# A change to a kernel

A Trainium2 kernel in raw Bass. Each change is traced through the code before it is run; then its result is given, and at the end why.

## The inputs

From the reference program:

~~~python
kernel_name = 'mk_seq_preln_d1_jaxref_r4_021d00'
~~~

The reference program's inputs, by name, type and shape:

~~~text
L0_attn_x: float32 [4, 2048, 256]
L0_attn_w_qkv: float32 [768, 256]
L0_attn_b_qkv: float32 [768]
L0_attn_w_o: float32 [256, 256]
L0_attn_b_o: float32 [256]
L0_ffn_w_gate: float32 [8, 256]
L0_ffn_w1: float32 [8, 256, 128]
L0_ffn_w2: float32 [8, 128, 256]
L0_ffn_w3: float32 [8, 256, 128]
L0_ffn_sw1: float32 [256, 256]
L0_ffn_sw2: float32 [256, 256]
L0_ffn_sw3: float32 [256, 256]
L0_ffn_expert_bias: float32 [8]
~~~

## The kernel

This version passes the check below. Parts that the changes do not touch are left out, as marked.

~~~python
from contextlib import ExitStack, nullcontext
import concourse.bass as bass
from concourse import mybir
F32, BF16, I32 = mybir.dt.float32, mybir.dt.bfloat16, mybir.dt.int32
ALU, ACT, AX = mybir.AluOpType, mybir.ActivationFunctionType, mybir.AxisListType
ds = bass.ds
B, L, D, H = 4, 2048, 256, 16
C = D // H
P = 128
TOK = B * L
TILES = TOK // P
GT = 4
GN = GT * P
GROUPS = TOK // GN
GPB = L // GN
DH = D // P
KT = L // P
HEADS = B * H
HPH = P // C
HID, NE, NG = 128, 8, 4
# ... lines 21 to 26 left out
NORM_UP = 1.02
def bcast(ap, pos, n):
    ap = ap.unsqueeze(pos)
    shape = list(ap.shape)
    shape[pos] = n
    return ap.broadcast_to(shape)
def wait_apart(eng, count, value, mark):
    eng.wait_ge(count, value)
    eng.sem_inc(mark, 1)
def flat(ap):
    return ap.rearrange("p a d -> p (a d)")
def qkv_stage(nc, sb, sem, ps, m):
# ... lines 39 to 45 stand in the diff
        vst = sb(ctx, "vst", [P, 2, H, GT, C], F32)
# ... lines 47 to 54 stand in the diff
        bn, aggr, veps_ready, rstd_ready, xln_ready = (sem("a_bn"), sem("a_aggr"), sem("a_veps_ready"), sem("a_rstd_ready"),
# ... lines 56 to 70 stand in the diff
            def load_x(b):
                for c in range(GPB):
                    sp.dma_start(m.x[:, ds((b * GPB + c) * GT, GT), :], m.xg[ds(b * GPB + c, 1)].rearrange("o p t d -> p (o t) d")).then_inc(x_ld, 16)
            def store_qk(b):
                for c in range(GPB):
                    for j in range(4):
                        wait_apart(sp, split_ready, b * (GPB * 4) + (c * 4 + j + 3), mark)
# ... lines 78 to 84 stand in the diff
                    sp.dma_start(m.v_dram[:, ds(b * H, H), c * GT * C:(c + 1) * GT * C],
                                 vst[:, c % 2, :, :, :].rearrange("p h t c -> p h (t c)")).then_inc(stored[c % 2], 16)
            load_x(0)
            with sp.Fori(0, B - 1) as b:
                wait_apart(sp, x_ld, b * (16 * GPB) + 16 * GPB, mark)
                load_x(b + 1)
                store_qk(b)
            store_qk(B - 1)
            for u in range(2):
                sp.wait_ge(stored[u], 96 * (GROUPS // 2 + 1))
            sp.wait_ge(fin, 4)
            for b in range(B):
                sp.dma_start(m.kmax_dram[b * H:(b + 1) * H, :].rearrange("(j h) n -> h j n", j=2), krow[:, :, :]).then_inc(k_stored, 16)
            sp.wait_ge(k_stored, 16 * B)
        @block.gpsimd
        def _(pool):
            def norm(g, c):
                wait_apart(pool, aggr, g + 1, mark)
                nc.gpsimd.tensor_scalar(veps[:, :], mv[:, c % 2, :, 1], EPS, None, ALU.add).then_inc(veps_ready, 1)
                pool.wait_ge(veps_ready, g + 1)
                nc.gpsimd.tensor_tensor(m.rstd1[:, ds(g * GT, GT)], veps[:, :], m.mhalf[:, 0:GT], ALU.pow).then_inc(rstd_ready, 1)
# ... lines 106 to 117 stand in the diff
                    g = b * GPB + c
                    if not (last and c == GPB - 1):
                        norm(g + 1, (c + 1) % GPB)
                    project(g, b, c)
# ... lines 122 to 133 stand in the diff
                    last = nc.vector.bn_stats(st6[:, c % 2, t, :], flat(m.x[:, ds(g * GT + t, 1), :]))
                last.then_inc(bn, 1)
                wait_apart(dve, bn, g + 1, mark)
                for t in range(GT):
                    last = nc.vector.bn_aggr(mv[:, c % 2, t, :], st6[:, c % 2, t, :])
# ... lines 139 to 186 stand in the diff
            dve.wait_ge(fin, 4)
# ... lines 188 to 255 stand in the diff
def attention_stage(nc, sb_of, sem_of, ps, m, exact):
    run = "_exact" if exact else ""
    def sem(name):
        return sem_of(name + run)
    def sb(ctx, name, shape, dt):
        return sb_of(ctx, name + run, shape, dt)
    def when_needed(eng):
# ... lines 263 to 267 left out
    STEPS = 4 * KT
    slot = [s % 3 for s in range(STEPS - 1)] + [1]
    back_to = [next(d for d in range(1, STEPS) if slot[(s - d) % STEPS] == slot[s]) for s in range(STEPS)]
    with ExitStack() as ctx:
# ... lines 272 to 274 left out
        vst = sb(ctx, "vst_b", [P, 2, KT * C], F32)
# ... lines 276 to 286 left out
        setup, mark = sem("b_setup"), sem("b_mark")
# ... lines 288 to 296 left out
        else:
            kept, fin, worst_turned = sem("b_kept"), sem("b_fin"), sem("b_worst_turned")
# ... lines 299 to 302 left out
        block = ctx.enter_context(nc.Block())
        @block.sync
        def _(sp):
            def load(n, u):
                row = 0
                for s, times in Q_GROUPS:
                    src = m.scr[0][s, ds(n * C, C), :]
                    sp.dma_start(qs[u][row:row + times * C, :], bcast(src, 0, times) if times > 1 else src).then_inc(qk_ld[u], 16)
                    row += times * C
                row = 0
                for s, parts in K_RUNS:
                    sp.dma_start(ks[u][row:row + parts * C, :], m.scr[1][s:s + parts, ds(n * C, C), :]).then_inc(qk_ld[u], 16)
                    row += parts * C
                sp.dma_start(vst[:, u, :], m.v_dram[:, ds(n, 1), :].rearrange("p o c -> p (o c)")).then_inc(v_ld[u], 16)
                if not exact:
                    sp.dma_start(qs[u][SR:SR + 1, :], m.qn_dram[ds(n, 1), :]).then_inc(qk_ld[u], 16)
                    sp.dma_start(ks[u][SR:SR + 1, :], m.kmax_dram[ds(n, 1), :]).then_inc(qk_ld[u], 16)
            def put_shift(n, u):
                if exact:
                    wait_apart(sp, shift_ready, n + 1, mark)
                    for a in range(2):
                        sp.dma_start(qs[u][SR + a:SR + a + 1, :], shift[:, u, a, :]).then_inc(shift_ld[u], 16)
            def store(n, u):
                wait_apart(sp, hd_done, n + 1, mark)
                for j in range(4):
                    sp.dma_start(m.heads_dram[ds(n * C, C), j * 512:(j + 1) * 512],
                                 hout[32 * j + C:32 * (j + 1), u, :]).then_inc(hd_stored[u], 16)
            def turn(i, first):
                for u in range(2):
                    put_shift(2 * i + (u - 2), u)
                    wait_apart(sp, sc_done, i * STEPS + (u - 1) * 2 * KT, mark)
                    load(2 * i + u, u)
                    if not (first and u == 0):
                        store(2 * i + (u - 3), 1 - u)
# ... lines 337 to 352 left out
        def _(pool):
            def stage_v(i, u):
                wait_apart(pool, v_ld[u], i * 16 + 16, mark)
                nc.gpsimd.tensor_copy(vs[:, u, :, C:2 * C], vst[:, u, :].rearrange("p (t c) -> p t c", c=C)).then_inc(v_staged, 1)
            with when_needed(pool):
                nc.gpsimd.memset(vs[:, :, :, 0:C], 1.0).then_inc(setup, 1)
                for u in range(2):
                    stage_v(0, u)
                with pool.Fori(1, PAIRS) as i:
                    for u in range(2):
                        wait_apart(pool, pv_done, i * (2 * KT) + (u - 1) * KT + PS, mark)
                        stage_v(i, u)
        @block.vector
        def _(dve):
# ... lines 367 to 393 left out
            def pair(i, last):
                for u in range(2):
                    n = 2 * i + u
                    if exact and not (last and u == 1):
                        row_max(n + 1, i + u, 1 - u)
                    finish(n, i, u)
            with when_needed(dve):
                for count, free in ((pv_done, PS), (o_evac, 2), (hd_stored[0], 64), (hd_stored[1], 64)):
                    dve.sem_inc(count, free)
                if exact:
                    for u in range(2):
                        nc.vector.memset(ks[u][SR:stack, :], 1.0).then_inc(setup, 1)
                    for count, free in ((mx_red, 1), (shift_ld[0], 32), (shift_ld[1], 32)):
                        dve.sem_inc(count, free)
# ... lines 408 to 412 left out
            if not exact:
                dve.wait_ge(kept, HEADS)
                nc.vector.reduce_max(worst[:, :], rcmax[:, :], AX.X).then_inc(fin, 1)
                dve.wait_ge(worst_turned, 1)
                nc.vector.reduce_max(verdict[:, 0:1], sc[0][0:1, 0, 0:P], AX.X).then_inc(fin, 1)
                dve.wait_ge(fin, 2)
                nc.vector.tensor_scalar(verdict[:, 1:2], verdict[:, 0:1], 1.0 / LEAST_SUM, None, ALU.is_le).then_inc(fin, 1)
                dve.wait_ge(fin, 3)
                nc.vector.tensor_scalar(m.flag[:, :], verdict[:, 1:2], -1.0, 1.0, ALU.mult, ALU.add).then_inc(fin, 1)
                dve.wait_ge(fin, 4)
        @block.scalar
        def _(act):
            with when_needed(act):
                with act.Fori(0, PAIRS) as i:
                    for s in range(STEPS):
                        if s % 2 == 0:
                            act.wait_ge(pv_done, i * (2 * KT) + s // 2 + 1)
                        act.wait_ge(sc_done, i * STEPS + s + 1)
                        half = s % 2
                        nc.scalar.activation(probs[:, s // 2 % PS, half * (L // 2):(half + 1) * (L // 2)], sc[slot[s]],
                                             ACT.Exp, scale=SCALE).then_inc(exp_done, 1)
        @block.tensor
        def _(pe):
            def max_scores(n, i, u):
# ... lines 437 to 444 left out
                nc.tensor.transpose(ob[u][0:KT, 0:P], rowmax[:, :], m.ident[:, :]).then_inc(rowT, 1)
                pe.wait_ge(shift_ld[u], i * 32 + 64)
                pe.wait_ge(shift_ready, n + 1)
            def scores(i, s, first):
                i, s, first = (i, s, first) if s < STEPS else (i + 1, s - STEPS, False)
                u, kt, half = s // (2 * KT), s // 2 % KT, s % 2
# ... lines 451 to 471 left out
            def pair(i, first, last):
                for t in range(2 * KT):
                    for s in (2 * t + 3, 2 * t + 4):
                        if not (last and s >= STEPS):
                            scores(i, s, first)
                    values(i, t // KT, t % KT)
            with when_needed(pe):
# ... lines 479 to 482 left out
                with pe.Fori(1, PAIRS - 1) as i:
                    pair(i, False, False)
                pair(PAIRS - 1, False, True)
            if not exact:
                pe.wait_ge(fin, 1)
                nc.tensor.transpose(sc[0][0:1, 0, 0:P], worst[:, :], m.ident[:, :]).then_inc(worst_turned, 1)
def dense_stage(nc, sb, sem, ps, m):
    with ExitStack() as ctx:
        hT = sb(ctx, "hT", [P, 2, DH, GN], F32)
# ... lines 492 to 498 stand in the diff
        th = sb(ctx, "th", [P, DH, GN], F32)
        gT = sb(ctx, "gT", [P, DH, GN], F32)
        y = sb(ctx, "y", [P, 2, GT, D], F32)
        hT_ld0, hT_ld1, xb_ready, ln1_ready, t1_ready = sem("c_hT_ld0"), sem("c_hT_ld1"), sem("c_xb_ready"), sem("c_ln1_ready"), sem("c_t1_ready")
        pj_done, x1_ready = sem("c_pj_done"), sem("c_x1_ready")
        bn, aggr, veps_ready, rstd_ready, xf_ready = (sem("c_bn"), sem("c_aggr"), sem("c_veps_ready"), sem("c_rstd_ready"),
                                                      sem("c_xf_ready"))
        ftr_done, fT_ready, lg_done, lg_evac = sem("c_ftr_done"), sem("c_fT_ready"), sem("c_lg_done"), sem("c_lg_evac")
        ab_done, th_ready, sg_ready, g_ready = sem("c_ab_done"), sem("c_th_ready"), sem("c_sg_ready"), sem("c_g_ready")
# ... lines 508 to 529 stand in the diff
            def load_heads(b, c):
                sp.dma_start(hT[:, c % 2, :, :], m.heads_dram[ds(b * D, D), c * GN:(c + 1) * GN]
                             .rearrange("(k p) n -> p k n", p=P)).then_inc(hT_ld[c % 2], 16)
            def store_out(g, u):
                wait_apart(sp, y_ready, g + 2, mark)
                sp.dma_start(m.og[ds(g, 1)].rearrange("o p t d -> p (o t) d"), y[:, u, :, :]).then_inc(stored, 16)
                wait_apart(sp, stored, g * 16 + 48, mark)
            def batch(b, last):
                for c in range(GPB):
                    if not (last and c >= GPB - 2):
                        wait_apart(sp, pj_done, b * GPB + (c + 2), mark)
                        load_heads(b + (c + 2) // GPB, (c + 2) % GPB)
                    store_out(b * GPB + c, c % 2)
            load_heads(0, 0)
            load_heads(0, 1)
            with sp.Fori(0, B - 1) as b:
                batch(b, False)
# ... lines 547 to 554 stand in the diff
                    g = b * GPB + c
                    pool.wait_ge(x1_ready, g + 1)
                    nc.gpsimd.tensor_tensor(xb[:, :, :], m.x[:, ds(g * GT, GT), :], bcast(m.bo[:, :], 1, GT), ALU.add).then_inc(xb_ready, 1)
                    wait_apart(pool, aggr, g + 1, mark)
                    nc.gpsimd.tensor_scalar(veps[:, :], mv[:, c % 2, :, 1], EPS, None, ALU.add).then_inc(veps_ready, 1)
                    pool.wait_ge(veps_ready, g + 1)
                    nc.gpsimd.tensor_tensor(m.rstd2[:, ds(g * GT, GT)], veps[:, :], m.mhalf[:, 0:GT], ALU.pow).then_inc(rstd_ready, 1)
# ... lines 562 to 574 stand in the diff
            with act.Fori(0, GROUPS) as g:
                feed(g, None)
        @block.vector
        def _(dve):
            nc.vector.tensor_scalar(m.sw2h[:, :, :], m.sw2[:, :, :], 0.5, None, ALU.mult).then_inc(half_ready, 1)
            def join(g, u):
                for t in range(GT):
                    last = nc.vector.tensor_scalar(t1[:, t, :], flat(m.x[:, ds(g * GT + t, 1), :]),
# ... lines 583 to 586 left out
                nc.vector.tensor_tensor(t1[:, :, :], t1[:, :, :], xb[:, :, :], ALU.add).then_inc(t1_ready, 1)
                dve.wait_ge(t1_ready, g + 1)
                dve.wait_ge(pj_done, g + 2)
                nc.vector.tensor_tensor(m.x[:, ds(g * GT, GT), :], t1[:, :, :], pj, ALU.add).then_inc(x1_ready, 1)
                wait_apart(dve, x1_ready, g + 2, mark)
                for t in range(GT):
                    last = nc.vector.bn_stats(st6[:, t, :], flat(m.x[:, ds(g * GT + t, 1), :]))
                last.then_inc(bn, 1)
                wait_apart(dve, bn, g + 1, mark)
                for t in range(GT):
                    last = nc.vector.bn_aggr(mv[:, u, t, :], st6[:, t, :])
                last.then_inc(aggr, 1)
                dve.wait_ge(aggr, g + 1)
                nc.vector.tensor_copy(m.stat2[:, ds(g * GT, GT), :], mv[:, u, :, :]).then_inc(kept, 1)
# ... lines 601 to 610 stand in the diff
                                                   op0=ALU.add, op1=ALU.mult).then_inc(sg_ready, 1)
                    dve.wait_ge(sg_ready, g * DH + k + 1)
                    if k == 0:
# ... lines 614 to 641 stand in the diff
                            last = nc.tensor.matmul(ab[h][:, o, :], w[:, k, h * P:(h + 1) * P], fT[:, k, :], start=(k == 0), stop=(k == DH - 1))
                    last.then_inc(ab_done, 1)
                pe.wait_ge(y_ready, g + 1)
                for t in range(GT):
# ... lines 646 to 658 stand in the diff
    QT = 2
    STEPS = TILES // QT
    BIG = 3.0e38
    with ExitStack() as ctx:
        w1 = sb(ctx, "w1", [P, DH, NE, HID], F32)
        w3 = sb(ctx, "w3", [P, DH, NE, HID], F32)
        w2 = sb(ctx, "w2", [P, NE, D], F32)
# ... lines 666 to 668 left out
        rest = RT * JE * 3 // 2
# ... lines 670 to 703 left out
        ab = ps[0:NE, 0:2, :]
# ... lines 705 to 711 left out
        block = ctx.enter_context(nc.Block())
        @block.sync
        def _(sp):
            for dst, src in ((w1, m.w1_dram), (w3, m.w3_dram)):
                for k in range(DH):
                    sp.dma_start(dst[:, k, :, :], src[:, k * P:(k + 1) * P, :].rearrange("e p h -> p e h")).then_inc(w_ld, 16)
            sp.dma_start(w2[:, :, :], m.w2_dram.rearrange("e p d -> p e d")).then_inc(w_ld, 16)
            sp.dma_start(rows[:, :], m.out_rows).then_inc(rows_ld, 16)
            sp.wait_ge(arow_ready, 1)
            for u in range(2):
                sp.dma_start(a2[u * JE:(u + 1) * JE, :], arow[:, :].rearrange("j (e h) -> j e h", h=HID)).then_inc(a_ld, 16)
            sp.wait_ge(final_ready, 1)
            sp.dma_start(m.out_rows, final[:, :]).then_inc(out_st, 16)
            sp.wait_ge(out_st, 16)
        @block.gpsimd
        def _(pool):
            nc.gpsimd.memset(ad[:, :, :], 0.0).then_inc(tabs_ready, 1)
            pool.wait_ge(ohw_ready, 1)
            quarter = RT // 4
            for i in range(4):
                s = slice(i * quarter, (i + 1) * quarter)
                nc.gpsimd.tensor_tensor(ohw[:, s, :, :], bcast(ohkw[:, :, :, :].rearrange("p t k e -> p (t k) e")[:, s, :], 3, NE),
                                        bcast(span[:, s, :], 2, NE), ALU.mult).then_inc(ohw_ready, 1)
        @block.scalar
        def _(act):
            act.wait_ge(shifted, 1)
            nc.scalar.activation(s8[0][:, :, :], s8[0][:, :, :], ACT.Exp).then_inc(exped, 1)
            with act.Fori(0, STEPS // 2) as i:
                for u in range(2):
                    q = 2 * i + u
                    act.wait_ge(oh_tr, q + 1)
                    act.wait_ge(a_done, q + 1)
                    nc.scalar.copy(ohT[:, u, :, :].rearrange("p t n -> p (t n)"), trb[u][:, 0:QT * P]).then_inc(ohT_ready, 1)
                    act.wait_ge(z_ready, q + 1)
                    act.wait_ge(sil_ready, q + 1)
                    nc.scalar.activation(th[:, u, :, :], z[:, u, :, :], ACT.Tanh, scale=0.5).then_inc(th_ready, 1)
        @block.vector
        def _(dve):
            for count, free in ((a_done, 2), (sil_ready, 2), (sum_done, 2), (z_ready, 0), (ohT_ready, 2)):
                if free:
                    dve.sem_inc(count, free)
# ... lines 753 to 759 left out
            lg = m.logits[:, :, :]
# ... lines 761 to 769 left out
            biased = s8[2]
# ... lines 771 to 824 left out
            with dve.Fori(0, STEPS // 2) as i:
                for u in range(2):
                    q = 2 * i + u
                    dve.wait_ge(a_done, q + 3)
                    V.tensor_tensor(z[:, u, :, :], ab2[u].rearrange("p (r h) -> p r h", h=HID),
                                    bcast(m.flatwk(wk, q), 2, HID), ALU.mult).then_inc(z_ready, 1)
                    dve.wait_ge(th_ready, q + 1)
                    dve.wait_ge(sum_done, q + 1)
                    V.scalar_tensor_tensor(out=sil[:, u, :, :], in0=th[:, u, :, :], scalar=1.0, in1=z[:, u, :, :],
                                           op0=ALU.add, op1=ALU.mult).then_inc(sil_ready, 1)
            dve.wait_ge(g_done, 1)
            V.tensor_tensor(hT[:, :, :], gb.rearrange("p j e -> p e j"), bT[:, :, :], ALU.mult).then_inc(h_ready, 1)
            dve.wait_ge(rows_ld, 16)
            dve.wait_ge(o_done, 1)
            V.tensor_tensor(final[:, :], rows[:, :], ob, ALU.add).then_inc(final_ready, 1)
        @block.tensor
        def _(pe):
# ... lines 842 to 896 left out
def preln_attention_moe(nc, x, w_qkvT, b_qk, b_v, w_oT, b_o, w_gateT, w1, w2, w3, sw1T, sw2T, sw3T, expert_bias,
                        ident, headsum, iota, upto, rowno, out):
    m = Memory()
    with ExitStack() as outer:
        def sb(ctx, name, shape, dt):
            return ctx.enter_context(nc.sbuf_tensor(name, shape, dt))
        def sem(name):
            return outer.enter_context(nc.semaphore(name))
        outer_sb = lambda name, shape, dt: sb(outer, name, shape, dt)
        ps = outer.enter_context(nc.psum_tensor("ps", [P, 8, 512], F32))
# ... lines 907 to 912 left out
        m.wqkv = outer_sb("wqkv", [P, DH, 3 * D], F32)
# ... lines 914 to 916 left out
        m.sw2h = m.wqkv[:, :, 0:D]
        m.sw3 = outer_sb("sw3", [P, DH, D], F32)
        m.wg = outer_sb("wg", [P, DH, NE], F32)
        m.bqk = outer_sb("bqk", [P, 4], F32)
        m.bv = outer_sb("bv", [P, D], F32)
        m.bo = outer_sb("bo", [P, D], F32)
        m.ebias = outer_sb("ebias", [P, NE], F32)
        m.ident = outer_sb("ident", [P, P], F32)
        m.identb = outer_sb("identb", [P, P], BF16)
        headsum_f = outer_sb("headsum_f", [P, HPH], F32)
        m.headsum = outer_sb("headsum", [P, HPH], BF16)
# ... lines 928 to 933 stand in the diff
        m.flag = outer_sb("flag", [1, 1], I32)
        m.scr = [nc.dram_tensor(f"{n}_parts", [3, B * D, L], BF16, kind="Internal").ap() for n in ("q", "k")]
        m.qn_dram = nc.dram_tensor("q_norms", [B * H, L], BF16, kind="Internal").ap()
        m.kmax_dram = nc.dram_tensor("k_largest", [B * H, L], BF16, kind="Internal").ap()
        m.v_dram = nc.dram_tensor("v", [P, B * H, KT * C], F32, kind="Internal").ap()
        m.heads_dram = nc.dram_tensor("heads", [B * D, L], F32, kind="Internal").ap()
# ... lines 940 to 958 left out
        with nc.Block() as block:
            @block.sync
            def _(sp):
                for dst, src in m.loads:
                    sp.dma_start(dst, src).then_inc(w_ld, 16)
            @block.vector
            def _(dve):
# ... lines 966 to 971 stand in the diff
                dve.wait_ge(fill, 1)
        qkv_stage(nc, sb, sem, ps, m)
        attention_stage(nc, sb, sem, ps, m, exact=False)
        attention_stage(nc, sb, sem, ps, m, exact=True)
        dense_stage(nc, sb, sem, ps, m)
        routed_stage(nc, sb, sem, ps, m)
def kernel(**inputs):
# ... lines 979 to 983 left out
    turned = lambda name: np.ascontiguousarray(whole[name].T)
# ... lines 985 to 1004 left out
~~~

## The check

Each version is built for the chip and then run in the instruction-level simulator with its race detector on. The run must end, and the outputs must be finite and agree with the reference within bounds. A version can fail by a data race, a semaphore race, a deadlock, NaN or inf, wrong values, a read of memory that it has not written, or a refusal by the build. The simulator fills memory that was never written with NaN and refuses most reads of bytes that still belong to an earlier tile. The race detector takes semaphore waits and drains, with what follows from them, as order. Queue order serves between TensorE's matmuls and transposes, except in the row-tile case below; on another engine it does not order a compute instruction's write after an earlier compute instruction's read, whatever the distance. It also counts as data races, when nothing orders them, two engines on one PSUM bank and 32-partition quadrant, reads included; two matmuls from different row tiles of one tiling mode into one bank and quadrant; and two Pool instructions in which different Q7 cores both read or both write the same 16 partitions, the cores being counted from each operand's start partition. A wait on an engine's compute instruction covers its earlier compute instructions. Most reads of SBUF or PSUM bytes last written under another tensor's name are refused, padding included.

## Change 1, to the kernel above

~~~diff
--- before.py
+++ after.py
@@ -39,7 +39,7 @@
     with ExitStack() as ctx:
         xln = sb(ctx, "xln", [P, 2, GT, D], F32)
         xT = sb(ctx, "xT", [P, 2, DH, GN], F32)
-        r = sb(ctx, "r", [P, 2, GN], F32)
+        r = sb(ctx, "r", [P, 4, GN], F32)
         r1 = sb(ctx, "r1", [P, 2, GN], F32)
         split = sb(ctx, "split", [P, 2, 4, 3, GN], BF16)
         sq = sb(ctx, "sq", [P, 4, GN], BF16)
@@ -47,8 +47,10 @@
         st6 = sb(ctx, "st6", [P, 2, GT, 6], F32)
         mv = sb(ctx, "mv", [P, 2, GT, 2], F32)
         veps = sb(ctx, "veps", [P, GT], F32)
+        q2 = sb(ctx, "q2", [HPH, 2, GN], F32)
         qn = sb(ctx, "qn", [HPH, 2, 2, GN], BF16)
         nmax = sb(ctx, "nmax", [HPH, 2, GROUPS], F32)
+        kmax2 = sb(ctx, "kmax2", [HPH, 2], F32)
         kmax = sb(ctx, "kmax", [HPH, 2], F32)
         krow = xln[0:HPH, :, :, :].rearrange("h u t d -> h (u t d)").bitcast(BF16)[:, 0:2 * L].rearrange("h (a n) -> h a n", a=2)
         x_ld, kept, mark = sem("a_x_ld"), sem("a_kept"), sem("a_mark")
@@ -56,15 +58,16 @@
                                                        sem("a_xln_ready"))
         tr_done, xT_ready, qk_done, v_done, v_evac = (sem("a_tr_done"), sem("a_xT_ready"), sem("a_qk_done"), sem("a_v_done"),
                                                       sem("a_v_evac"))
-        r_ready, hi_ready, r1_ready, mid_ready, split_ready = (sem("a_r_ready"), sem("a_hi_ready"), sem("a_r1_ready"),
-                                                               sem("a_mid_ready"), sem("a_split_ready"))
+        r_ready, r1_ready, mid_ready, split_ready = sem("a_r_ready"), sem("a_r1_ready"), sem("a_mid_ready"), sem("a_split_ready")
+        q2_ready, qn_ready = sem("a_q2_ready"), sem("a_qn_ready")
         stored = [sem("a_stored0"), sem("a_stored1")]
         sq_ready, nrm_done, nrm_red = sem("a_sq_ready"), sem("a_nrm_done"), sem("a_nrm_red")
         fin, k_stored = sem("a_fin"), sem("a_k_stored")
+        kmax_red = sem("a_kmax_red")
         tr = ps[:, 0:2, :]
         qkb = ps[:, 2:4, :]
         vb = ps[:, 4:6, :].rearrange("p a (t d) -> p a t d", t=2)
-        nb = ps[0:HPH, 6, :]
+        nb = [ps[0:HPH, 6, :], ps[0:HPH, 7, :]]
         block = ctx.enter_context(nc.Block())
         @block.sync
         def _(sp):
@@ -78,7 +81,7 @@
                         sp.dma_start(m.scr[j // 2][:, ds(b * D + (j % 2) * P, P), c * GN:(c + 1) * GN]
                                      .rearrange("s p n -> p s n"),
                                      split[:, c % 2, j, :, :]).then_inc(stored[c % 2], 16)
-                    wait_apart(sp, nrm_red, b * (4 * GPB) + (4 * c + 3), mark)
+                    wait_apart(sp, qn_ready, b * (2 * GPB) + (2 * c + 2), mark)
                     sp.dma_start(m.qn_dram[ds(b * H, H), c * GN:(c + 1) * GN].rearrange("(j h) n -> h j n", j=2),
                                  qn[:, c % 2, :, :]).then_inc(stored[c % 2], 16)
                     wait_apart(sp, v_evac, b * GPB + (c + 2), mark)
@@ -106,12 +109,15 @@
             def project(g, b, c):
                 for j in range(4):
                     n = g * 4 + j
-                    pool.wait_ge(r1_ready, n + 3)
+                    pool.wait_ge(r1_ready, n + 5)
                     wait_apart(pool, stored[c % 2], b * 192 + 96 * (c // 2 + 1), mark)
                     nc.gpsimd.tensor_copy(split[:, c % 2, j, 1, :], r1[:, j % 2, :]).then_inc(mid_ready, 1)
                     pool.wait_ge(mid_ready, n + 1)
                     nc.gpsimd.tensor_tensor(split[:, c % 2, j, 2, :], r1[:, j % 2, :], split[:, c % 2, j, 1, :],
                                             ALU.subtract).then_inc(split_ready, 1)
+                for j in range(2):
+                    pool.wait_ge(q2_ready, g * 2 + j + 3)
+                    nc.gpsimd.tensor_tensor(qn[:, c % 2, j, :], q2[:, j, :], bcast(m.half[0:HPH, 0], 1, GN), ALU.pow).then_inc(qn_ready, 1)
             norm(0, 0)
             def batch(b, last):
                 for c in range(GPB):
@@ -122,12 +128,14 @@
             with pool.Fori(0, B - 1) as b:
                 batch(b, False)
             batch(B - 1, True)
+            pool.wait_ge(fin, 2)
+            nc.gpsimd.tensor_tensor(kmax[:, :], kmax2[:, :], bcast(m.half[0:HPH, 0], 1, 2), ALU.pow).then_inc(fin, 1)
         @block.vector
         def _(dve):
-            for count, free in ((r_ready, 2), (r1_ready, 2), (split_ready, 2), (xT_ready, 1), (v_done, 2), (v_evac, 1),
-                                (nrm_done, 4), (nrm_red, 1), (tr_done, 2), (stored[0], 96), (stored[1], 96)):
+            for count, free in ((r_ready, 4), (r1_ready, 4), (split_ready, 2), (xT_ready, 1), (v_done, 2), (v_evac, 1),
+                                (nrm_done, 4), (nrm_red, 2), (qn_ready, 2), (q2_ready, 2), (tr_done, 2), (stored[0], 96), (stored[1], 96)):
                 dve.sem_inc(count, free)
-            def norm(g, b, c):
+            def statistics(g, b, c):
                 if c == 0:
                     wait_apart(dve, x_ld, b * (16 * GPB) + 16 * GPB, mark)
                 for t in range(GT):
@@ -139,48 +147,56 @@
                 last.then_inc(aggr, 1)
                 dve.wait_ge(aggr, g + 1)
                 nc.vector.tensor_copy(m.stat1[:, ds(g * GT, GT), :], mv[:, c % 2, :, :]).then_inc(kept, 1)
+            def normalise(g, c):
                 dve.wait_ge(tr_done, g + 1)
                 dve.wait_ge(rstd_ready, g + 1)
                 for t in range(GT):
                     nc.vector.tensor_scalar(xln[:, c % 2, t, :], flat(m.x[:, ds(g * GT + t, 1), :]),
                                             mv[:, c % 2, t, 0:1], m.rstd1[:, ds(g * GT + t, 1)],
                                             ALU.subtract, ALU.mult).then_inc(xln_ready, 1)
-            def project(g, b, c):
-                dve.wait_ge(stored[c % 2], b * 192 + 96 * (c // 2 + 1))
+            def parts(g, c):
                 for j in range(4):
                     n = g * 4 + j
-                    dve.wait_ge(r_ready, n + 3)
-                    nc.vector.tensor_copy(split[:, c % 2, j, 0, :], r[:, j % 2, :]).then_inc(hi_ready, 1)
-                    dve.wait_ge(hi_ready, n + 1)
+                    dve.wait_ge(r_ready, n + 5)
                     dve.wait_ge(split_ready, n + 1)
-                    nc.vector.tensor_tensor(r1[:, j % 2, :], r[:, j % 2, :], split[:, c % 2, j, 0, :],
+                    nc.vector.tensor_tensor(r1[:, j % 2, :], r[:, j, :], split[:, c % 2, j, 0, :],
                                             ALU.subtract).then_inc(r1_ready, 1)
                     dve.wait_ge(nrm_done, n + 1)
                     nc.vector.tensor_tensor(sq[:, j, :], split[:, c % 2, j, 0, :], split[:, c % 2, j, 0, :],
                                             ALU.mult).then_inc(sq_ready, 1)
+            def rest(g, b, c):
                 dve.wait_ge(v_done, g + 3)
-                for a in range(2):
-                    for t in range(2):
-                        last = nc.vector.tensor_tensor(
-                            vst[:, c % 2, :, 2 * a + t, :],
-                            vb[:, a, t, :].rearrange("p (h c) -> p h c", c=C),
-                            m.bv[:, :].rearrange("p (h c) -> p h c", c=C), ALU.add)
-                last.then_inc(v_evac, 1)
-                for j in range(2, 4):
+                dve.wait_ge(stored[c % 2], b * 192 + 96 * (c // 2 + 1))
+                nc.vector.tensor_tensor(vst[:, c % 2, :, :, :], vb.rearrange("p a t (h c) -> p h (a t) c", c=C),
+                                        bcast(m.bv[:, :].rearrange("p (h c) -> p h c", c=C), 2, GT), ALU.add).then_inc(v_evac, 1)
+                for j in range(4):
                     dve.wait_ge(nrm_done, g * 4 + j + 5)
-                    nc.vector.reduce_max(nmax[:, j - 2, ds(g, 1)], nb, AX.X).then_inc(nrm_red, 1)
-            norm(0, 0, 0)
+                    if j < 2:
+                        dve.wait_ge(qn_ready, g * 2 + j + 1)
+                        nc.vector.tensor_scalar(q2[:, j, :], nb[j % 2], NORM_UP, None, ALU.mult).then_inc(nrm_red, 1)
+                        dve.wait_ge(nrm_red, g * 4 + j + 3)
+                        dve.sem_inc(q2_ready, 1)
+                    else:
+                        nc.vector.reduce_max(nmax[:, j - 2, ds(g, 1)], nb[j % 2], AX.X).then_inc(nrm_red, 1)
+            statistics(0, 0, 0)
+            normalise(0, 0)
             def batch(b, last):
                 for c in range(GPB):
                     g = b * GPB + c
-                    if not (last and c == GPB - 1):
-                        norm(g + 1, b + (c + 1) // GPB, (c + 1) % GPB)
-                    project(g, b, c)
+                    more = not (last and c == GPB - 1)
+                    if more:
+                        statistics(g + 1, b + (c + 1) // GPB, (c + 1) % GPB)
+                    parts(g, c)
+                    if more:
+                        normalise(g + 1, (c + 1) % GPB)
+                    rest(g, b, c)
             with dve.Fori(0, B - 1) as b:
                 batch(b, False)
             batch(B - 1, True)
-            dve.wait_ge(nrm_red, GROUPS * 4 + 1)
-            nc.vector.reduce_max(kmax[:, :], nmax[:, :, :], AX.X).then_inc(fin, 1)
+            dve.wait_ge(nrm_red, GROUPS * 4 + 2)
+            nc.vector.reduce_max(kmax[:, :], nmax[:, :, :], AX.X).then_inc(kmax_red, 1)
+            dve.wait_ge(kmax_red, 1)
+            nc.vector.tensor_scalar(kmax2[:, :], kmax[:, :], NORM_UP, None, ALU.mult).then_inc(fin, 1)
             nc.vector.memset(krow[:, :, :], -1.0).then_inc(fin, 1)
             dve.wait_ge(fin, 3)
             nc.vector.tensor_tensor(krow[:, :, :], krow[:, :, :], bcast(kmax[:, :], 2, L), ALU.mult).then_inc(fin, 1)
@@ -188,68 +204,67 @@
             dve.wait_ge(kept, GROUPS)
         @block.scalar
         def _(act):
-            def norm(g, c):
+            def turned(g, c):
                 act.wait_ge(tr_done, g + 3)
                 act.wait_ge(v_done, g + 1)
                 nc.scalar.copy(xT[:, c % 2, 0, :], tr[:, 0, :])
                 nc.scalar.copy(xT[:, c % 2, 1, :], tr[:, 1, :]).then_inc(xT_ready, 1)
-            def project(g, b, c):
+            def biased(g, b, c):
+                act.wait_ge(stored[c % 2], b * 192 + 96 * (c // 2 + 1))
                 for j in range(4):
                     n = g * 4 + j
                     act.wait_ge(qk_done, n + 1)
                     act.wait_ge(r1_ready, n + 1)
-                    nc.scalar.activation(r[:, j % 2, :], qkb[:, j % 2, :], ACT.Identity,
-                                         bias=m.bqk[:, j:j + 1]).then_inc(r_ready, 1)
-                act.wait_ge(stored[c % 2], b * 192 + 96 * (c // 2 + 1))
-                for j in range(2):
-                    act.wait_ge(nrm_done, g * 4 + j + 5)
-                    nc.scalar.activation(qn[:, c % 2, j, :], nb, ACT.Sqrt, scale=NORM_UP).then_inc(nrm_red, 1)
+                    nc.scalar.activation(split[:, c % 2, j, 0, :], qkb[:, j % 2, :], ACT.Identity, bias=m.bqk[:, j:j + 1])
+                    nc.scalar.activation(r[:, j, :], qkb[:, j % 2, :], ACT.Identity, bias=m.bqk[:, j:j + 1]).then_inc(r_ready, 1)
+            turned(0, 0)
+            def batch(b, last):
+                for c in range(GPB):
+                    g = b * GPB + c
+                    biased(g, b, c)
+                    if not (last and c == GPB - 1):
+                        turned(g + 1, (c + 1) % GPB)
+            with act.Fori(0, B - 1) as b:
+                batch(b, False)
+            batch(B - 1, True)
+        @block.tensor
+        def _(pe):
+            def norm(g, c):
+                pe.wait_ge(xT_ready, g + 1)
+                for t in range(GT):
+                    pe.wait_ge(xln_ready, g * GT + t + 1)
+                    for k in range(DH):
+                        last = nc.tensor.transpose(tr[:, k, t * P:(t + 1) * P], xln[:, c % 2, t, k * P:(k + 1) * P], m.ident[:, :])
+                last.then_inc(tr_done, 1)
+            def qk(g, c):
+                pe.wait_ge(xT_ready, g + 2)
+                for j in range(4):
+                    pe.wait_ge(r_ready, g * 4 + j + 3)
+                    for k in range(DH):
+                        last = nc.tensor.matmul(qkb[:, j % 2, :], m.wqkv[:, k, j * P:(j + 1) * P], xT[:, c % 2, k, :],
+                                                start=(k == 0), stop=(k == DH - 1))
+                    last.then_inc(qk_done, 1)
+            def v(g, c):
+                pe.wait_ge(v_evac, g + 1)
+                for t in range(GT):
+                    for k in range(DH):
+                        last = nc.tensor.matmul(vb[:, t // 2, t % 2, :], xT[:, c % 2, k, t * P:(t + 1) * P],
+                                                m.wqkv[:, k, 2 * D:3 * D], start=(k == 0), stop=(k == DH - 1))
+                last.then_inc(v_done, 1)
+            def norms(g):
+                for j in range(4):
+                    pe.wait_ge(sq_ready, g * 4 + j + 1)
+                    pe.wait_ge(nrm_red, g * 4 + j + 1)
+                    nc.tensor.matmul(nb[j % 2], m.headsum[:, :], sq[:, j, :], start=True, stop=True).then_inc(nrm_done, 1)
             norm(0, 0)
             def batch(b, last):
                 for c in range(GPB):
                     g = b * GPB + c
+                    qk(g, c)
+                    v(g, c)
                     if not (last and c == GPB - 1):
                         norm(g + 1, (c + 1) % GPB)
-                    project(g, b, c)
-            with act.Fori(0, B - 1) as b:
-                batch(b, False)
-            batch(B - 1, True)
-            act.wait_ge(fin, 2)
-            nc.scalar.activation(kmax[:, :], kmax[:, :], ACT.Sqrt, scale=NORM_UP).then_inc(fin, 1)
-        @block.tensor
-        def _(pe):
-            def norm(g, c):
-                pe.wait_ge(xT_ready, g + 1)
-                for t in range(GT):
-                    pe.wait_ge(xln_ready, g * GT + t + 1)
-                    for k in range(DH):
-                        last = nc.tensor.transpose(tr[:, k, t * P:(t + 1) * P], xln[:, c % 2, t, k * P:(k + 1) * P], m.ident[:, :])
-                last.then_inc(tr_done, 1)
-            def project(g, c):
-                pe.wait_ge(xT_ready, g + 2)
-                for j in range(4):
-                    pe.wait_ge(r_ready, g * 4 + j + 1)
-                    for k in range(DH):
-                        last = nc.tensor.matmul(qkb[:, j % 2, :], m.wqkv[:, k, j * P:(j + 1) * P], xT[:, c % 2, k, :],
-                                                start=(k == 0), stop=(k == DH - 1))
-                    last.then_inc(qk_done, 1)
-                pe.wait_ge(v_evac, g + 1)
-                for t in range(GT):
-                    for k in range(DH):
-                        last = nc.tensor.matmul(vb[:, t // 2, t % 2, :], xT[:, c % 2, k, t * P:(t + 1) * P],
-                                                m.wqkv[:, k, 2 * D:3 * D], start=(k == 0), stop=(k == DH - 1))
-                last.then_inc(v_done, 1)
-                for j in range(4):
-                    pe.wait_ge(sq_ready, g * 4 + j + 1)
-                    pe.wait_ge(nrm_red, g * 4 + j + 1)
-                    nc.tensor.matmul(nb, m.headsum[:, :], sq[:, j, :], start=True, stop=True).then_inc(nrm_done, 1)
-            norm(0, 0)
-            def batch(b, last):
-                for c in range(GPB):
-                    g = b * GPB + c
-                    if not (last and c == GPB - 1):
-                        norm(g + 1, (c + 1) % GPB)
-                    project(g, c)
+                    norms(g)
             with pe.Fori(0, B - 1) as b:
                 batch(b, False)
             batch(B - 1, True)
@@ -492,7 +507,7 @@
         fT = sb(ctx, "fT", [P, DH, GN], F32)
         xb = sb(ctx, "xb", [P, GT, D], F32)
         t1 = sb(ctx, "t1", [P, GT, D], F32)
-        xf = sb(ctx, "xf", [P, 2, GT, D], F32)
+        xf = sb(ctx, "xf", [P, GT, D], F32)
         st6 = sb(ctx, "st6c", [P, GT, 6], F32)
         mv = sb(ctx, "mvc", [P, 2, GT, 2], F32)
         veps = sb(ctx, "vepsc", [P, GT], F32)
@@ -508,22 +523,12 @@
         so_done, y_ready, stored = sem("c_so_done"), sem("c_y_ready"), sem("c_stored")
         hT_ld = [hT_ld0, hT_ld1]
         half_ready, kept, mark = sem("c_half_ready"), sem("c_kept"), sem("c_mark")
+        pj = ps[:, 0:2, :].rearrange("p a (t d) -> p (a t) d", t=2)
         tr = ps[:, 0:2, :]
-        pj = ps[:, 2:4, :].rearrange("p a (t d) -> p (a t) d", t=2)
-        so = ps[:, 4:6, :].rearrange("p a (t d) -> p (a t) d", t=2)
-        lg = ps[:, 4, 0:GT * NE].rearrange("p (t e) -> p t e", e=NE)
-        ab = [ps[:, 6:8, :], ps[:, 0:2, :]]
+        so = ps[:, 2:4, :].rearrange("p a (t d) -> p (a t) d", t=2)
+        lg = ps[:, 2, 0:GT * NE].rearrange("p (t e) -> p t e", e=NE)
+        ab = [ps[:, 4:6, :], ps[:, 6:8, :]]
         block = ctx.enter_context(nc.Block())
-        def pipeline(eng, join, feed):
-            join(0, 0)
-            with eng.Fori(0, GROUPS // 2 - 1) as i:
-                for u in range(2):
-                    join(2 * i + (u + 1), 1 - u)
-                    feed(2 * i + u, u)
-            g = GROUPS - 2
-            join(g + 1, 1)
-            feed(g, 0)
-            feed(g + 1, 1)
         @block.sync
         def _(sp):
             sp.sem_inc(stored, 32)
@@ -547,8 +552,8 @@
             batch(B - 1, True)
         @block.gpsimd
         def _(pool):
-            for count, free in ((pj_done, 1), (x1_ready, 1), (ftr_done, 2), (fT_ready, 1),
-                                (lg_evac, 1), (g_ready, 2), (so_done, 1), (y_ready, 1)):
+            for count, free in ((pj_done, 1), (x1_ready, 1), (ftr_done, 1), (fT_ready, 1), (lg_evac, 1), (g_ready, 1),
+                                (so_done, 1), (y_ready, 1)):
                 pool.sem_inc(count, free)
             with pool.Fori(0, B) as b:
                 for c in range(GPB):
@@ -562,13 +567,13 @@
         @block.scalar
         def _(act):
             def feed(g, u):
-                act.wait_ge(ftr_done, g + 3)
+                act.wait_ge(ftr_done, g + 2)
                 nc.scalar.copy(fT[:, 0, :], tr[:, 0, :])
                 nc.scalar.copy(fT[:, 1, :], tr[:, 1, :]).then_inc(fT_ready, 1)
                 for k in range(DH):
                     act.wait_ge(ab_done, g * DH + k + 1)
                     if k == 0:
-                        act.wait_ge(g_ready, g + 2)
+                        act.wait_ge(g_ready, g + 1)
                     nc.scalar.activation(th[:, k, :], ab[k][:, 0, :], ACT.Tanh, scale=0.5).then_inc(th_ready, 1)
                 act.wait_ge(lg_done, g + 1)
                 nc.scalar.copy(m.logits[:, ds(g * GT, GT), :], lg).then_inc(lg_evac, 1)
@@ -601,10 +606,10 @@
                 dve.wait_ge(rstd_ready, g + 1)
                 dve.wait_ge(ftr_done, g + 1)
                 for t in range(GT):
-                    last = nc.vector.tensor_scalar(xf[:, u, t, :], flat(m.x[:, ds(g * GT + t, 1), :]),
+                    last = nc.vector.tensor_scalar(xf[:, t, :], flat(m.x[:, ds(g * GT + t, 1), :]),
                                                    mv[:, u, t, 0:1], m.rstd2[:, ds(g * GT + t, 1)], ALU.subtract, ALU.mult)
                 last.then_inc(xf_ready, 1)
-            def feed(g, u):
+            def gate(g):
                 for k in range(DH):
                     dve.wait_ge(th_ready, g * DH + k + 1)
                     nc.vector.scalar_tensor_tensor(out=th[:, k, :], in0=th[:, k, :], scalar=1.0, in1=ab[k][:, 0, :],
@@ -614,28 +619,51 @@
                         dve.wait_ge(so_done, g + 1)
                     last = nc.vector.tensor_tensor(gT[:, k, :], th[:, k, :], ab[k][:, 1, :], ALU.mult)
                 last.then_inc(g_ready, 1)
+            def put_out(g, u):
                 dve.wait_ge(so_done, g + 2)
                 dve.wait_ge(stored, g * 16 + 16)
                 nc.vector.tensor_tensor(y[:, u, :, :], m.x[:, ds(g * GT, GT), :], so, ALU.add).then_inc(y_ready, 1)
-            pipeline(dve, join, feed)
+            def pair(i, first, last):
+                for u in range(2):
+                    g = 2 * i + u
+                    if not (first and u == 0):
+                        put_out(2 * i + (u - 1), 1 - u)
+                    if not (last and u == 1):
+                        join(2 * i + (u + 1), 1 - u)
+                    gate(g)
+            join(0, 0)
+            pair(0, True, False)
+            with dve.Fori(1, GROUPS // 2 - 1) as i:
+                pair(i, False, False)
+            pair(GROUPS // 2 - 1, False, True)
+            put_out(GROUPS - 1, 1)
         @block.tensor
         def _(pe):
             pe.wait_ge(half_ready, 1)
-            def join(g, u):
+            def project(g, u):
                 pe.wait_ge(hT_ld[u], (g - u) * 8 + 16)
-                pe.wait_ge(x1_ready, g + 1)
+                pe.wait_ge(fT_ready, g + 1)
                 for t in range(GT):
                     for k in range(DH):
                         last = nc.tensor.matmul(pj[:, t, :], hT[:, u, k, t * P:(t + 1) * P], m.wo[:, k, :], start=(k == 0), stop=(k == DH - 1))
                 last.then_inc(pj_done, 1)
-            def feed(g, u):
+            def turn(g):
+                pe.wait_ge(x1_ready, g + 2)
                 pe.wait_ge(xf_ready, g + 1)
+                for t in range(GT):
+                    for k in range(DH):
+                        last = nc.tensor.transpose(tr[:, k, t * P:(t + 1) * P], xf[:, t, k * P:(k + 1) * P], m.ident[:, :])
+                last.then_inc(ftr_done, 1)
+            def add_shared(g):
+                pe.wait_ge(lg_evac, g + 2)
                 pe.wait_ge(g_ready, g + 2)
                 for t in range(GT):
                     for k in range(DH):
-                        last = nc.tensor.transpose(tr[:, k, t * P:(t + 1) * P], xf[:, u, t, k * P:(k + 1) * P], m.ident[:, :])
-                last.then_inc(ftr_done, 1)
+                        last = nc.tensor.matmul(so[:, t, :], gT[:, k, t * P:(t + 1) * P], m.sw2h[:, k, :], start=(k == 0), stop=(k == DH - 1))
+                last.then_inc(so_done, 1)
+            def widen(g):
                 pe.wait_ge(fT_ready, g + 2)
+                pe.wait_ge(g_ready, g + 1)
                 for h in range(DH):
                     for o, w in ((0, m.sw1), (1, m.sw3)):
                         for k in range(DH):
@@ -646,13 +674,21 @@
                     for k in range(DH):
                         last = nc.tensor.matmul(lg[:, t, :], fT[:, k, t * P:(t + 1) * P], m.wg[:, k, :], start=(k == 0), stop=(k == DH - 1))
                 last.then_inc(lg_done, 1)
-                pe.wait_ge(lg_evac, g + 2)
-                pe.wait_ge(g_ready, g + 3)
-                for t in range(GT):
-                    for k in range(DH):
-                        last = nc.tensor.matmul(so[:, t, :], gT[:, k, t * P:(t + 1) * P], m.sw2h[:, k, :], start=(k == 0), stop=(k == DH - 1))
-                last.then_inc(so_done, 1)
-            pipeline(pe, join, feed)
+            def pair(i, first, last):
+                for u in range(2):
+                    g = 2 * i + u
+                    turn(g)
+                    if not (first and u == 0):
+                        add_shared(2 * i + (u - 1))
+                    if not (last and u == 1):
+                        project(2 * i + (u + 1), 1 - u)
+                    widen(g)
+            project(0, 0)
+            pair(0, True, False)
+            with pe.Fori(1, GROUPS // 2 - 1) as i:
+                pair(i, False, False)
+            pair(GROUPS // 2 - 1, False, True)
+            add_shared(GROUPS - 1)
 def routed_stage(nc, sb, sem, ps, m):
     RT = 2 * TILES
     JE = NE * NE
@@ -928,6 +964,7 @@
         m.ones = outer_sb("ones", [P, P], F32)
         m.zeros = outer_sb("zeros", [P, P], F32)
         m.mhalf = outer_sb("mhalf", [P, GT], F32)
+        m.half = outer_sb("half", [P, 1], F32)
         m.iota = outer_sb("iota", [P, NE], F32)
         m.upto = outer_sb("upto", [P, NE, NE], F32)
         m.rowno = outer_sb("rowno", [P, 2 * TILES], F32)
@@ -966,6 +1003,7 @@
                 nc.vector.memset(m.ones[:, :], 1.0)
                 nc.vector.memset(m.zeros[:, :], 0.0)
                 nc.vector.memset(m.mhalf[:, :], -0.5)
+                nc.vector.memset(m.half[:, :], 0.5)
                 dve.wait_ge(w_ld, 16 * len(m.loads))
                 nc.vector.tensor_copy(m.headsum[:, :], headsum_f[:, :])
                 nc.vector.tensor_copy(m.identb[:, :], m.ident[:, :]).then_inc(fill, 1)
~~~

### Trace

1. Hunks in order.
 - `r` grows to 4 slots. `q2`, `kmax2` and `kmax_red` are new. `hi_ready` goes, while `q2_ready` and `qn_ready` come.
 - `nb` becomes a list over banks 6 and 7.
 - SP waits on `qn_ready` before the qn store.
 - Pool waits `r1_ready, n + 5`, then computes `qn` by pow from `q2`. It also computes `kmax` by pow.
 - DVE credits change and its work splits into statistics, normalise, parts and rest.
 - ACT writes the high part of `split` and `r`. The Sqrt calls go.
 - PE order becomes qk, v, norm, norms.
 - Dense stage: `xf` has one slot, `pj` and `tr` share banks 0-1, `so`/`lg` move to 2-3, `ab` to 4-7, and the pipeline is reordered.
 - `m.half` is added and filled with 0.5.

2. `r`. ACT waits `r1_ready, n + 1` with credit 4, so at n = 4 the count 5 means r1 of n = 0 is done and slot 0 is free. PE waits `r_ready, g * 4 + j + 3`, credit 4. At n = 2 that is 5, so r of n = 0 has been read from `qkb[0]`, and the preceding split activation on ACT is covered by it. DVE waits `r_ready, n + 5`, which is exactly item n. These closed counts agree.

3. Could ACT overwrite `split[..., 0, :]` while DVE still reads it for `sq`? The slot returns after two groups. At n = 8, ACT needs `r1_ready` 9, which is r1 of n = 4. DVE issued that after the `sq` of n = 0, and a wait on an instruction covers the earlier ones. The stores are covered by `stored[c % 2]`, which ACT now waits for at the top of `biased`. `r1` is guarded by `split_ready, n + 1` with credit 2: at n = 2 this is 3, the Pool subtraction of n = 0.

4. Norm banks. PE waits `nrm_red, g * 4 + j + 1`, credit 2. At n = 2 that is 3, so the evacuation of item 0 from bank 6 is complete. At n = 63, the last, it is 64, which is item 61 in bank 7. DVE waits `nrm_done, g * 4 + j + 5`, credit 4, which is item n itself. `sq` reuse waits `nrm_done, n + 1`, the matmul of n - 4.

5. `q2`. DVE waits `qn_ready, g * 2 + j + 1`, credit 2. At g = 1, j = 0 the value is 3, so the first pow has read slot 0. After `wait_ge(nrm_red, g * 4 + j + 3)` it raises `q2_ready`. For g = 0, j = 0 that is credit 2 plus this one instruction. Pool waits `q2_ready, g * 2 + j + 3`, matching. Both pow operands are SBUF, and `m.half` is written in the opening block before `fill`.

6. The reader of `qn`. Is the SP wait counted with the credit? The wait is `wait_apart(sp, qn_ready, b * (2 * GPB) + (2 * c + 2), mark)`, or 2g + 2. DVE starts with `(qn_ready, 2)`. The two pows of group g bring the count to 2 + 2(g + 1) = 2g + 4.
 - g = 0: the wait asks for 2, met by the credit alone.
 - g = 1: it asks for 4, met by group 0's pows.
 - g = 15: it asks for 32, and group 15 finishes at 34.
 So each wait is one whole group short. The replaced wait was on `nrm_red` at 4g + 3 with credit 1, which equalled 1 + 4g + 2, the two Sqrt results of that same group.

7. Does an earlier wait on SP close this? The four before it are `split_ready` up to 4g + 6, which is Pool's last subtraction of group g. Pool issues the `qn` pows after those subtractions, so that wait orders nothing about the pows. `v_evac` is waited for only after the qn DMA is issued. `mark` merely counts. Nothing orders Pool's write of `qn[:, c % 2, j, :]` before the DMA that reads it.
 In group 0 the pows also need `q2`, which follows `normalise(1, 1)`, PE's transposes, the norm matmuls and the `vst` evacuation. The DMA is released much earlier and would likely fetch unwritten `qn` bytes. In the reverse direction, Pool's `stored[c % 2]` wait for group g precedes its pow but covers only group g - 2. The write and the read of group g are therefore unordered both ways.

8. Stage ends. `kmax_red` orders the maximum before `kmax2`. `fin` reaches 2 from DVE's scaling and memset, then 3 from Pool's pow, then 4. `krow` aliases `xln`, whose transposes precede the last `nrm_done` on PE. The final `nrm_red` wait is 64 + 2, matching credit 2.

9. Progress in the first stage. PE runs qk(g), v(g), norm(g+1), norms(g). DVE's `parts(g)` needs only norms of g - 1, and `normalise(g+1)` precedes `rest(g)`, so norm(g+1) is fed. The `xT` and `tr` waits keep their counts. No cycle appears.

10. Dense banks 0-1. `project(g)` waits `fT_ready, g + 1`, credit 1, so ACT has read `tr` of g - 1. `turn(g)` waits `x1_ready, g + 2`, so DVE has read `pj` of g. `lg` lies in bank 2 with `so`: the logits matmuls of g sit behind `y_ready, g + 1`, meaning put_out(g - 1) is done, and `add_shared(g)` waits `lg_evac, g + 2`. `ab` waits `g_ready, g + 1`, and single-slot `xf` waits `ftr_done, g + 1` with credit 1. Each count reaches the previous reader.

11. Dense order. PE turn(1) needs join(1), which DVE runs before gate(0). add_shared(0) needs gate(0). put_out(0) then frees join(2), whose pj comes from project(2) after fT(1). The final `add_shared(15)` meets `put_out(15, 1)`. The chain advances.

12. Weighing. Everything counted agrees except the SP wait of step 6, which ignores the credit of 2 and leaves the qn DMA unordered with Pool's two pows in all 16 groups. The missing order holds on every schedule. Its companion is the unwritten first-group data, which could instead surface as an uninitialised read, depending on which check speaks first. A data race on `qn` is the expected first failure.

Verdict before the run: it fails with a data race (chance of passing: 3 in 100).

### Result

The version read memory that it had not written, or went out of bounds.

~~~text
RuntimeError: Attempt to read data for sbuf tensor qn (id: 45) accessed memory that's uninitialized
~~~

## Trying a fix

Step 6 found this fault: SP's `qn_ready` wait ignores the credit of 2, so 2g + 2 admits the store before group g's two pows. The message's unwritten `qn` is that store's source. The wait must ask for 2g + 4.

~~~diff
--- before.py
+++ after.py
@@ -82,5 +82,5 @@
                                      .rearrange("s p n -> p s n"),
                                      split[:, c % 2, j, :, :]).then_inc(stored[c % 2], 16)
-                    wait_apart(sp, qn_ready, b * (2 * GPB) + (2 * c + 2), mark)
+                    wait_apart(sp, qn_ready, b * (2 * GPB) + (2 * c + 4), mark)
                     sp.dma_start(m.qn_dram[ds(b * H, H), c * GN:(c + 1) * GN].rearrange("(j h) n -> h j n", j=2),
                                  qn[:, c % 2, :, :]).then_inc(stored[c % 2], 16)
~~~

The count 2g + 4 includes the credit and both pows of group g, so each store follows its `qn` writes; the last wait, 34, equals the final total. Pool's pows do not depend on the store of their own group, so no cycle arises: reuse looks two groups back. The remaining risk is a fault in the reordered stages that the early stop hid, though their printed counts agree. Chance of passing: 88 in 100.

The patched version passed the check.

The run confirms that a `qn` wait of 2g + 4 passes the check; the patched version was not run on a chip. The patch cures the fault, because each store now follows its own group's two pows. It gives up an overlap that was never valid and keeps the rest of the change. Dropping the `qn_ready` credit instead would stall DVE, whose first `q2` wait asks for 1.

## Why change 1 failed

The rule that decides the case comes from the code's semaphore arithmetic: a consumer's wait must include the credit as well as the increments it needs. Before the change, the `nrm_red` wait at 4g + 3 did so, with a credit of 1, and covered that group's two Sqrts. A chip would be harmed too: nothing makes the DMA wait for the pows, so it can store old bytes as norms in any group (not run).

The trace in hindsight. The cause was found in steps 6 and 7; the wrong step is 12: "A data race on `qn` is the expected first failure." It ranked the missing order as certain and the unwritten data as a companion. Step 7 already held the contrary evidence: "The DMA is released much earlier and would likely fetch unwritten `qn` bytes."

The printed code pointed to a read of unwritten memory. In group 0 no earlier pow exists, and the first pow sits behind `q2_ready` 3, after the norm matmul and much DVE work. The check refuses such a read when the first `qn` DMA executes, which was likely before Pool's conflicting write had been issued.

The counts that decide the other steps hold: 32 against 34 at g = 15, `r1_ready` 9 at n = 8, and `nrm_red` 64 at n = 63. The patched version passed with one wait changed, so the check found no second fault behind this one.

To carry over. When a consumer's wait moves to a new semaphore that starts with a credit, its target must be the credit plus every increment that it needs up to that trip. The first trip shows the plainest error: a target that the credit alone meets lets the consumer go before any producer. If the buffer then has no earlier writer and its producer sits behind a long chain, expect the unwritten read to be reported before the race.
